# A change to a kernel

A Trainium2 kernel in raw Bass for eight cores. Each change is traced through the code before it is run; then its result is given, and at the end why.

## The inputs

From the reference program:

~~~python
kernel_name = 'mk_cond_seq_d1_seqx_r2_6d04ed'
~~~

The reference program's inputs, by name, type and shape, before any split over the cores:

~~~text
x: float32 [16, 512, 512]
cond_1024: float32 [16, 512]
L0_cond_ln1_w: float32 [512]
L0_cond_ln1_b: float32 [512]
L0_cond_ln2_w: float32 [512]
L0_cond_ln2_b: float32 [512]
L0_cond_wq: float32 [512, 512]
L0_cond_bq: float32 [512]
L0_cond_wk: float32 [512, 512]
L0_cond_bk: float32 [512]
L0_cond_wv: float32 [512, 512]
L0_cond_bv: float32 [512]
L0_cond_wo: float32 [512, 512]
L0_cond_bo: float32 [512]
L0_cond_wt_attn: float32 [512, 1024]
L0_cond_bt_attn: float32 [1024]
L0_cond_wt_ffn: float32 [512, 1024]
L0_cond_bt_ffn: float32 [1024]
L0_cond_w1: float32 [512, 2048]
L0_cond_b1: float32 [2048]
L0_cond_w2: float32 [2048, 512]
L0_cond_b2: float32 [512]
~~~

## The kernel

This version passes the check below. Parts that the changes do not touch are left out, as marked.

~~~python
from contextlib import ExitStack
import concourse.bass as bass
from concourse import mybir
ALU = mybir.AluOpType
ACT = mybir.ActivationFunctionType
AX = mybir.AxisListType
F32 = mybir.dt.float32
F32R = mybir.dt.float32r
P = 128
HI, LO = 0, 1
PASSES = [(HI, HI), (HI, LO), (LO, HI)]
Q_LO, Q_HI, K_HI, K_LO = range(4)
STACK_PARTS = [slice(Q_HI, K_HI + 1), slice(Q_LO, K_HI + 1, 2), slice(Q_HI, K_LO + 1, 2)]
EPS = 1e-5
DMA = 16
VECS = ("ln1_w", "ln1_b", "ln2_w", "ln2_b", "bq", "bk", "bv", "bt_attn", "bt_ffn", "b1")
def r(ap):
    return ap.bitcast(F32R)
def wait(eng, sem, value):
    if value > 0:
        eng.wait_ge(sem, value)
def conditioned_layer(nc, x, condT_in, vecs, wq, wk, wv, wo, bo, wt_attn, wt_ffn, w1, w2, b2, out):
    NB, T, D = x.shape
    KF = w1.shape[0]
    HD = 32
    NH = D // HD
    TT = T // P
    KD = D // P
    HG = P // HD
    NG = NH // HG
    RING = 8
    SUB = 4
    VW = 2 * HD + 1
    HALF = D // 2
    SCALE = float(HD) ** -0.5
# ... lines 36 to 42 left out
    place = [(nc.sbuf_base + 63) // 64 * 64]
    def at(name, shape, offset):
        return nc.alloc_sbuf_tensor_at(name, shape, F32, offset=offset)
    def take(n_bytes):
        offset = place[0]
        place[0] += (n_bytes + 63) // 64 * 64
        assert place[0] <= nc.sbuf_usable_end
        return offset
    def sb(name, shape):
        n = 4
        for s in shape[1:]:
            n *= s
        return at(name, shape, take(n))
    ident = sb("ident", [P, P])
# ... lines 57 to 69 left out
    xnT_place = take(2 * KD * T * 4)
    xnT = at("xnT", [P, 2, KD, T], xnT_place)
    staging = sb("staging", [P, 4, T])
# ... lines 73 to 75 left out
    W_BYTES, FRING, RAW = 2 * KD * D * 4, 5, 4
    AHEAD = 3
# ... lines 78 to 85 left out
    TILE = T * 4
    p_place, pf_place, halves_place, attnT_place = take(8 * TILE), take(4 * TILE), take(4 * TILE), take(8 * TILE)
    p_hi = at("p_hi", [P, 4, T], p_place)
    p_lo = at("p_lo", [P, 4, T], p_place + 4 * TILE)
    p_full = at("p_full", [P, 4, T], pf_place)
    u_place = take(2 * TILE)
    u_sb = at("u_sb", [VW, 2, T], u_place)
    rows = at("rows", [P, 2, T], u_place)
    ROW = 96
    halves = at("halves", [P, 2, 2, T], halves_place)
    third_halves = at("third_halves", [P, 2, T], qkv_place + (FRING - 1) * 2 * D * 4)
    attnT = at("attnT", [P, 2, NG, T], attnT_place)
    wt_raw = [[at(f"wt_raw_attn{h}", [P, KD, D], p_place + h * 4 * TILE) for h in range(2)],
              [at(f"wt_raw_ffn{h}", [P, KD, D], xnT_place + (1 - h) * 4 * TILE) for h in range(2)]]
    w_raw = {"k": at("w_raw_k", [P, 2, KD, HALF], pf_place), "q": at("w_raw_q", [P, 2, KD, HALF], halves_place),
             "v": at("w_raw_v", [P, 2, KD, HALF], xnT_place), "o": at("w_raw_o", [P, 2, KD, HALF], p_place + 4 * TILE)}
    t_rows = [[at(f"t_rows_attn{h}", [NB, D], attnT_place + h * TILE) for h in range(2)], [xt, xt]]
    staging_second = at("staging_second", [P, 4, T], xnT_place + 4 * TILE)
    sums = sb("sums", [HG * 16, T // 16])
    recips = sb("recips", [HG * 16, 3, T // 16])
# ... lines 106 to 108 left out
    stack_place = take(2 * RING * T * 4)
    stack = at("stack", [P, 2, RING, T], stack_place)
    xt_second = at("xt_second", [P, T], stack_place)
    f_mod = at("f_mod", [P, KD, T], stack_place)
# ... lines 113 to 117 left out
    with ExitStack() as whole:
        def sem(name):
            return whole.enter_context(nc.semaphore(name))
        st_pair, s_pair = (whole.enter_context(nc.psum_tensor(f"{name}_pair", [P, 2, 512], F32)) for name in ("st", "s"))
        ps = [pair[:, e, :] for pair in (st_pair, s_pair) for e in range(2)]
        ps += [whole.enter_context(nc.psum_tensor(f"ps{i}", [P, 512], F32)) for i in range(4, 8)]
        ST, S, G, TR, U = ps[0:2], ps[2:4], ps[4:6], ps[6], ps[7]
        ACC, HB, TB = ps[0:4], ps[4:6], ps[6:8]
# ... lines 126 to 130 left out
        t_ready, t_copied, t_turned = sem("t_ready"), sem("t_copied"), sem("t_turned")
# ... lines 132 to 137 left out
        qk_ready, qk_hi, qk_lo = sem("qk_ready"), sem("qk_hi"), sem("qk_lo")
        stack_landed = [sem(f"stack_landed{i}") for i in range(RING)]
# ... lines 140 to 161 left out
        W_PIECES = [("k", 0), ("q", 0), ("v", 0), ("k", 1), ("q", 1), ("v", 1), ("o", 0), ("o", 1)]
        W_FIRST = 2
        W_SPLIT_AT = {36: ("v", 0), 41: ("k", 1), 45: ("q", 1), 46: ("v", 1), 51: ("o", 0), 54: ("o", 1)}
        def whole_slot(t):
            return [SUB * t + s for s in range(SUB)]
        UNITS = [("k", 0, 2, whole_slot(0)), ("q", 0, 2, whole_slot(1)), ("v", 0, 2, whole_slot(2)),
                 ("k", 0, 3, whole_slot(3)), ("q", 0, 3, whole_slot(4)), ("v", 0, 3, whole_slot(5)),
                 ("o", -1, 0, [24, 25, 27]), ("o", -1, 1, [28, 30, 31]), ("o", -1, 2, [33, 34, 36]),
                 ("o", -1, 3, [37, 38, 40]), ("k", 1, 0, whole_slot(9)), ("q", 1, 0, whole_slot(10)),
                 ("v", 1, 0, whole_slot(11)), ("k", 1, 1, whole_slot(12)), ("q", 1, 1, whole_slot(13)),
                 ("v", 1, 1, [55, 57, 59, 60])]
        SPREAD = [[0, 1, 3, 4], [5, 6, 8, 9], [11, 12, 14, 15], [16, 17, 18, 19], [20, 22, 23, 24], [26, 28, 30, 31]]
        FIRST = {("v", 0): [44, 44, 45, 45], ("k", 1): [46] * SUB, ("q", 1): [48, 48, 50, 51], ("v", 1): [52, 53, 54, 55]}
        def unit_slots(b, i):
            kind, _, n, slots = UNITS[i]
            if b == 0 and i < len(SPREAD):
                return SPREAD[i]
            return FIRST.get((kind, n), slots) if b == -1 else slots
        def evacuated_at(b, i):
            kind, rel, n, _ = UNITS[i]
            if b == -1 and n == 1 and kind in "kq":
                return 47 if kind == "k" else 52
            if (kind, rel, n) == ("k", 1, 1):
                return 53
            if (kind, rel, n) == ("k", 0, 3) and b:
                return 18
            return unit_slots(b, i)[-1] + 1
        TURNS = sorted([(36 if t == 8 else SUB * t + 1, "neg", (t + 2) // NH, (t + 2) % NH // 2) for t in range(0, NH, 2)]
# ... lines 190 to 192 left out
        ATTN_AT = [{37: (0, 0), 51: (0, 1)}, {3: (-1, 2), 18: (-1, 3), 47: (0, 0), 54: (0, 1)}]
        RECIP_AT = {23: (0, 0), 39: (0, 1), 55: (0, 2), 7: (-1, 3)}
        STACK_LATE = {45: [(1, 0)], 47: [(1, 1)], 48: [(1, 2)], 49: [(1, 3)], 57: [(1, 4)], 58: [(1, 5)], 60: [(1, 6)]}
        STACK_AT = {-1: {45: [(1, 0)], 47: [(1, 1)], 48: [(1, 2)], 49: [(1, 3)],
                         54: [(1, 4)], 56: [(1, 5)], 60: [(1, 6)], 62: [(1, 7)]},
                    0: STACK_LATE | {12: [(0, 8)], 13: [(0, 9)], 14: [(0, 10)], 16: [(0, 11)],
                                     26: [(0, 12)], 27: [(0, 13)], 29: [(0, 14)], 32: [(0, 15)]},
                    1: {0: [(0, 7)], 10: [(0, 8)], 11: [(0, 9)], 13: [(0, 10)], 16: [(0, 11)],
                        26: [(0, 12)], 27: [(0, 13)], 29: [(0, 14)], 32: [(0, 15)]}}
        WARM_UP = 10
        BIAS_AT = {9: 0, 10: 1}
        STEPS = NB * KF
        FIRST_PIECES = 2 * AHEAD
        FW_LOAD_AT = {40: 0, 41: 1, 42: 2, 43: 3, 53: 4, 60: 5, 61: 6}
        FW_SPLIT_AT = {52: 0, 57: 2, 58: 1, 60: 3, 62: 4}
        FIRST_ORDER = [0, 2, 1, 3, 4, 5]
        UP_AT = {55: (0, [0]), 56: (0, [1]), 57: (0, [2]), 59: (0, [3]),
                 60: (1, [0]), 61: (1, [1]), 62: (1, [2]), 63: (1, [3])}
        F_LAG = 1
        ATTN_STEP, RECIP_STEP, SPREAD_STEP = {1: 2, 3: 3}, 1, 2
        O_STEP = {4 + n: n for n in range(TT)}
        RES_STEP = {5 + n: n for n in range(TT)}
        STATS_STEP = {6 + n: n for n in range(TT)}
        TURN_STEP = {10 + f: f for f in range(KD)}
        DONE_STEP = {KF + 1: 0, STEPS: 1}
        WT_LOAD_AT = {(-1, 50): 1, (0, 5): 0}
        CONDITION_AT = {(-1, 58): (1, 0), (-1, 59): (1, 1), (-1, 61): (1, 2), (-1, 62): (1, 3),
                        (0, 10): (0, 0), (0, 11): (0, 1), (0, 12): (0, 2), (0, 13): (0, 3)}
        T_COPY_AT, T_TURN_AT, MODULATION_AT = {(-1, 63): 1, (0, 14): 0}, {(0, 2): 1, (0, 15): 0}, {(0, 3): "scale", (0, 16): "shift"}
        T_BANKS = [[ps[4], ps[5]], [TR, U]]
        MOD_BANK = [[ps[7][:, 0:KD * NB], ps[6][:, 0:KD * NB]], [TR[:, 0:KD * NB]] * 2]
        POOL_KT = [(), ()]
        ADD_HALVES_AT = {27: (0, 0), 43: (0, 1), 59: (0, 2), 11: (-1, 3)}
        MOMENTS_AT, ROWS_AT = 15, {16: 0, 17: 1, 19: 2, 20: 3}
        RESID_AT = {3: 0, 7: 1, 13: 2, 17: 3}
        MOMENTS2_AT, ROWS2_AT = 44, [47, 47, 48, 48]
        UNMAXED = NH * NB - 4
        def halves_for(bb, g):
            return third_halves if (bb, g) == (NB - 1, 2) else halves[:, g % 2]
        def f_bank(f):
            return TR if f % 2 == 0 else G[1]
        def staging_for(bb, g):
            return staging_second if (bb, g) == (0, 1) else staging
        def s_banks(bb, pair):
            first = bb == 0 and pair < SUB * HG // 2
            return (ST, st_pair) if first and pair % 2 == 0 else (S, s_pair)
        def u_bank(head):
            return S[0] if head >= UNMAXED and head % 2 == 0 else U
        def splits_on_pool(n):
            return n % SUB in POOL_KT[n // 64]
        def pair_split(eng, m):
            wait(eng, split_dve, m + 1)
            wait(eng, split_pool, sum(splits_on_pool(n) for n in range(2 * m + 2)))
        def unit_index(kind, b, n):
            if kind in "qk":
                return 2 * KD * b + 2 * n + (kind == "q")
            return 4 * b + n
        def bank_freed(b, i):
            freed = {"k": qk_lo, "q": qk_lo, "v": v_lo, "o": res_done}
            j, back = i - 2, 0
            while True:
                if j < 0:
                    j, back = j + len(UNITS), back + 1
                kind, rel, n, _ = UNITS[j]
                if b - back < -1:
                    return freed[kind], 0
                if not 0 <= b - back + rel < NB:
                    j -= 2
                    continue
                return freed[kind], unit_index(kind, b - back + rel, n) + 1
# ... lines 263 to 275 left out
        def passes(one_pass):
            for b in range(-1, NB):
                one_pass(b, {rel for rel in (-1, 0, 1) if 0 <= b + rel < NB})
        def lagging(tau, lag):
            u = tau - lag
            return (0 if u >= 0 else -1), (u % 64) // SUB, u % SUB
        def weights_split(eng, n, h):
            i = W_PIECES.index((n, h))
            if i < W_FIRST:
                eng.wait_ge(w_lo_first, i + 1)
            else:
                eng.wait_ge(w_lo_done, i + 1 - W_FIRST)
        def first_order(part):
            early = [(part, j) for j, (a, _) in enumerate(PASSES) if a == HI]
            late = [(k, j) for k in range(KD) for j, (a, _) in enumerate(PASSES) if a == LO]
            return early + late * (part == KD - 1)
        def fw_split(eng, j):
            if j < FIRST_PIECES:
                wait(eng, fw_lo_first, FIRST_ORDER.index(j) + 1)
            else:
                wait(eng, fw_lo, j + 1 - FIRST_PIECES)
        def fw_piece(j):
            i, words = j // 2, raw[:, j % RAW, :]
            if j % 2 == 0:
                return w1_ring[:, i % FRING, HI], w1_ring[:, i % FRING, LO], words.rearrange("p (k n) -> p k n", k=KD)
            return w2_ring[:, i % FRING, HI], w2_ring[:, i % FRING, LO], words
        def w_piece(n, h):
            c = slice(h * HALF, (h + 1) * HALF)
            return w_at[n][:, HI, :, c], w_at[n][:, LO, :, c], w_raw[n][:, h]
        def out_projection(pe, bank, n, part):
            for m in range(4 * part, 4 * part + 4):
                g, j = m // 3, m % 3
                a, c = PASSES[j]
                last = pe.matmul(bank[:], r(attnT[:, a, g, n * P:(n + 1) * P]), r(w_o[:, c, g, :]),
                                 start=(m == 0), stop=(m == 11))
            return last
        def downs(eng, n):
            if n <= 0:
                return
            b, c = divmod(n, KF)
            if c == 0:
                wait(eng, acc_ready, TT * b)
            else:
                wait(eng, down_done, (KF - 1) * b + c)
        with nc.Block() as block:
            @block.tensor
            def _(pe):
                def condition(i, h, k):
                    if k % 2 == 0:
                        pe.wait_ge(wt_landed[i][h][k // 2], DMA)
                    last = pe.matmul(T_BANKS[i][h][0:NB, :], condT[:, k, :], wt_raw[i][h][:, k, :],
                                     start=(k == 0), stop=(k == KD - 1))
                    if k == KD - 1:
                        last.then_inc(t_ready, 1)
                def turn_condition(i, h):
                    pe.wait_ge(t_copied, 2 * i + 2 - h)
                    for k in range(KD):
                        last = pe.transpose(MOD_BANK[i][h][:, k * NB:(k + 1) * NB], t_rows[i][h][0:NB, k * P:(k + 1) * P],
                                            ident[0:NB, 0:NB])
                    last.then_inc(t_turned, 1)
                def project(b, i, part):
                    kind, rel, n, subs = UNITS[i]
                    bank, bb = G[i % 2], b + rel
                    if part == 0:
                        wait(pe, *bank_freed(b, i))
                        if (bb, n) == (0, 0) and kind in "qk":
                            pe.wait_ge(w_hi_done, W_PIECES.index((kind, 0)) + 1)
                        elif bb == 0:
                            for h in ((0, 1) if kind == "o" else (n // 2,)):
                                weights_split(pe, kind, h)
                    if kind in "qk":
                        if kind == "k" and n == 0:
                            wait(pe, xn_lo, KD * bb + part + 1)
                        order = [(k, j) for k, j in first_order(part)] if (bb, n) == (0, 0) else [(part, j) for j in range(3)]
                        for k, j in order:
                            a, c = PASSES[j]
                            if (bb, n, k, a) == (0, 0, 0, LO):
                                weights_split(pe, kind, 0)
                            last = pe.matmul(bank[:], r(w_at[kind][:, a, k, n * P:(n + 1) * P]),
                                             r(lnT[bb][:, c, k, :]), start=(part == 0 and (k, j) == order[0]),
                                             stop=(part == KD - 1 and (k, j) == order[-1]))
                        if part == KD - 1:
                            last.then_inc(qk_ready, 1)
                    elif kind == "v":
                        half, tile = n // 2, 2 * (n % 2) + part // 2
                        o = bank[:, (part // 2) * HALF:(part // 2 + 1) * HALF]
                        for k in (2 * (part % 2), 2 * (part % 2) + 1):
                            for j, (a, c) in enumerate(PASSES):
                                last = pe.matmul(o, r(lnT[bb][:, a, k, tile * P:(tile + 1) * P]),
                                                 r(w_at["v"][:, c, k, half * HALF:(half + 1) * HALF]),
# ... lines 366 to 374 left out
                def attend(b, live, tau):
                    rel, h, kt0 = lagging(tau, 4)
                    for kt in (kt0, kt0 + 1) if rel in live else ():
                        n = 64 * (b + rel) + SUB * h + kt
                        pair_split(pe, n // 2)
                        if n == 0:
                            wait(pe, mod_done, 1)
                            wait(pe, t_copied, 3)
                        if kt == 0:
                            last_heads = NH * (b + rel) + h >= UNMAXED
# ... lines 385 to 391 left out
                        pe.matmul(u_bank(NH * (b + rel) + h)[0:VW, :], r(v_op[:, kt, h, :]), r(p_lo[:, kt, :]),
                                  start=False, stop=(kt == TT - 1)).then_inc(av_done, 1)
                def up(i, parts=range(KD)):
                    b, c = i // KF, i % KF
                    if parts[0] == 0:
# ... lines 397 to 401 left out
                        fw_split(pe, 2 * i)
                    for k in parts:
                        if c == 0:
                            wait(pe, fn_lo, KD * b + k + 1)
                        for j, (a, d) in enumerate(PASSES):
                            last = pe.matmul(HB[i % 2][:], r(w1_ring[:, i % FRING, a, k, :]), r(fnT[b][:, d, k, :]),
                                             start=(k == 0 and j == 0), stop=(k == KD - 1 and j == 2))
                    if parts[-1] == KD - 1:
                        last.then_inc(h_ready, 1)
                def spread_recips(bb, g):
                    wait(pe, recip_row_landed, 2 * DMA * (NG * bb + g + 1))
                    pe.matmul(TR[:], r(head_ones[ROW:ROW + 2 * HG, :]), r(rows[ROW:ROW + 2 * HG, 1, :]),
                              start=True, stop=True).then_inc(recip_spread, 1)
                def one_pass(b, live):
                    if b == 0:
                        pe.wait_ge(ones_done, 2)
                        pe.wait_ge(head_ones_step, 4)
                    for tau in range(64):
                        t, s = tau // SUB, tau % SUB
                        if 0 in live and tau % 2 == 0:
# ... lines 422 to 426 left out
                            for e in range(2):
                                pe.matmul(ST[e][:], r(stack[0:97, 1, t % RING, (s + e) * P:(s + e + 1) * P]),
                                          r(stack[0:97, 0, t % RING, :]), start=True, stop=True).then_inc(st_ready, 1)
                        if tau % 2 == 0:
                            attend(b, live, tau)
                        rel, h = (t + 4) // NH, (t + 4) % NH
                        if rel in live and tau % 2 == 0:
                            pair = (SUB * h + s) // 2
                            wait(pe, max_done, 32 * (b + rel) + pair - (b == -1))
                            if s == 0:
                                wait(pe, stack_landed[h % RING], 3 * DMA * (2 * (b + rel) + h // RING + 1))
                            for e in range(2):
                                pe.matmul(s_banks(b + rel, pair)[0][e][:], r(stack[0:96, 0, h % RING, (s + e) * P:(s + e + 1) * P]),
                                          r(stack[0:96, 1, h % RING, :]), start=True, stop=True).then_inc(s_ready, 1)
                        for i, (_, rel, _, _) in enumerate(UNITS):
                            for part, slot in enumerate(unit_slots(b, i)):
                                if slot == tau and rel in live:
                                    project(b, i, part)
                        for i, (when, kind, rel, n) in enumerate(TURNS):
                            if when != tau or rel not in live or (kind == "x" and b == -1):
                                continue
                            if kind == "neg":
# ... lines 449 to 454 left out
                                pe.transpose(TR[0:2 * TT, 0:P], neg_max[:, n % 2].rearrange("p h q -> p (h q)"),
                                             ident[:]).then_inc(neg_turned, 1)
                            elif kind == "recip":
                                wait(pe, *turn_bank_freed(b, i))
# ... lines 459 to 477 left out
                        if (b, tau) in T_TURN_AT:
                            if T_TURN_AT[b, tau] == 1:
                                pe.wait_ge(neg_copied, 2)
                            turn_condition(1, T_TURN_AT[b, tau])
                        if b == NB - 1 and tau in UP_AT:
                            up(*UP_AT[tau])
                pe.wait_ge(ident_done, 1)
                for _ in range(WARM_UP):
                    pe.matmul(ps[7][:, 0:P], ident[:], ident[:], start=True, stop=True)
                pe.wait_ge(cond_landed, DMA)
                for k in range(KD):
                    condition(0, 1, k)
                pe.wait_ge(z_done, 2)
                for f in range(KD):
                    for q in range(2):
                        pe.transpose(ps[f][:, q * P:(q + 1) * P], xz[:, q, f * P:(f + 1) * P], ident[:])
                for k in range(KD):
                    condition(0, 0, k)
                    if k == 1:
                        turn_condition(0, 1)
                pe.wait_ge(z_done, TT)
                for f in range(KD):
                    for q in range(2, TT):
                        last = pe.transpose(ps[f][:, q * P:(q + 1) * P], xz[:, q, f * P:(f + 1) * P], ident[:])
                    last.then_inc(x_turned, 1)
                    if f == 2:
                        turn_condition(0, 0)
                passes(one_pass)
                def down(i):
                    b, c = i // KF, i % KF
                    wait(pe, hid_lo, i + 1)
                    fw_split(pe, 2 * i + 1)
                    if i == 0:
                        wait(pe, full_done, 32 * NB)
                        wait(pe, max_done, 32 * NB)
                        wait(pe, u_copied, NH * NB - 1)
                    for q in range(TT):
                        if c == 0 and b:
                            wait(pe, acc_read, TT * (b - 1) + q + 1)
                        for j, (a, d) in enumerate(PASSES):
                            last = pe.matmul(ACC[q][:], r(hid[:, 2 * (i % 2) + a, q * P:(q + 1) * P]),
                                             r(w2_ring[:, i % FRING, d, :]), start=(c == 0 and j == 0),
                                             stop=(c == KF - 1 and j == 2))
                        if c == KF - 1:
                            last.then_inc(acc_ready, 1)
                    if c < KF - 1:
                        last.then_inc(down_done, 1)
# ... lines 525 to 555 left out
            def _(act):
                def round_weight(n, h):
                    hi, _, words = w_piece(n, h)
                    act.wait_ge(w_landed[n, h], DMA)
                    act.activation(r(hi), words, ACT.Copy).then_inc(w_hi_done, 1)
                def round_fw(j):
                    hi, _, words = fw_piece(j)
                    act.wait_ge(fw_landed[j % RAW], DMA * (j // RAW + 1))
                    if j % 2 == 0:
                        wait(act, h_ready, j // 2 - FRING + 1)
                    else:
                        downs(act, j // 2 - FRING + 1)
                    if j == 2 * (FRING - 1):
                        wait(act, attn_lo, NG + 3)
                    act.activation(r(hi), words, ACT.Copy).then_inc(fw_hi, 1)
                def copy_condition(i, h):
                    act.wait_ge(t_ready, 2 * i + 2 - h)
                    if i:
                        act.wait_ge(xn_lo, KD)
                        act.wait_ge(t_turned, 3 - h)
                    act.activation(t_rows[i][h][0:NB, :], T_BANKS[i][h][0:NB, :], ACT.Copy).then_inc(t_copied, 1)
                def evacuate(b, i):
                    kind, rel, n, _ = UNITS[i]
                    bank, bb = G[i % 2], b + rel
                    if kind in "qk":
                        wait(act, qk_ready, unit_index(kind, bb, n) + 1)
                        if kind == "k":
                            for j in range(HG):
                                if (bb, n) == (0, 2):
                                    wait(act, stack_landed[j], 3 * DMA)
                                if (bb, n) != (0, 1):
                                    wait(act, stack_landed[(n + 1) % 2 * HG + j], 3 * DMA * (2 * bb + (n + 1) // 2))
                        part, bias = (K_HI, col["bk"]) if kind == "k" else (Q_HI, col["bq"])
                        act.activation(r(staging_for(bb, n)[:, part, :]), bank[:], ACT.Identity,
# ... lines 590 to 596 left out
                def copy_u(bb, h):
                    wait(act, av_done, 64 * bb + SUB * h + 4)
                    wait(act, halves_landed[h % 2], 2 * DMA * (8 * bb + h // 2))
                    wait(act, sum_landed[h % 2], DMA * (8 * bb + h // 2))
                    act.activation(u_sb[:, h % 2, :], u_bank(NH * bb + h)[0:VW, :], ACT.Copy).then_inc(u_copied, 1)
                def attention_hi(bb, g):
                    wait(act, normed, NG * bb + g + 1)
                    wait(act, o_ready, 4 * bb)
                    if bb == 0 and g == 0:
                        act.wait_ge(qk_ready, 2 * KD)
                        act.wait_ge(v_ready, 4)
                    act.activation(r(attnT[:, HI, g, :]), halves_for(bb, g)[:, 0, :], ACT.Identity,
                                   bias=vec[:, col["bv"] + g:col["bv"] + g + 1]).then_inc(attn_hi, 1)
                def modulate_second(b, f, bank):
                    wait(act, f_turned, KD * b + f + 1)
                    wait(act, st_ready, 64 * NB - 16)
                    act.activation(f_mod[:, f, :], bank[:], ACT.Identity, bias=mod[:, 1, 1, f, b:b + 1],
                                   scale=mod[:, 1, 0, f, b:b + 1]).then_inc(ft_copied, 1)
                def one_pass(b, live):
                    if b == 0:
                        act.wait_ge(w_lo_done, len(W_PIECES) - W_FIRST)
                    for tau in range(64):
# ... lines 619 to 646 left out
                        if s == 2:
                            rel, h = (0, t - 1) if t >= 1 else (-1, NH - 1)
                            if rel in live:
                                copy_u(b + rel, h)
                        if (b, tau) in T_COPY_AT:
                            copy_condition(1, T_COPY_AT[b, tau])
                        if b == -1 and tau in W_SPLIT_AT:
                            round_weight(*W_SPLIT_AT[tau])
                        for i, (kind, rel, _, _) in enumerate(UNITS):
                            if evacuated_at(b, i) == tau and rel in live and kind != "o":
                                evacuate(b, i)
                        if b >= 0 and tau in ATTN_AT[b]:
                            rel, g = ATTN_AT[b][tau]
                            attention_hi(b + rel, g)
                def modulate_first(f):
                    act.wait_ge(x_turned, f + 1)
                    act.wait_ge(mod_done, 1)
                    wait(act, xn_lo, f - 1)
                    act.activation((xt, xt_second)[f % 2][:], ps[f][:], ACT.Identity, bias=mod[:, 0, 1, f, 0:1],
                                   scale=mod[:, 0, 0, f, 0:1]).then_inc(xt_copied, 1)
# ... lines 667 to 692 left out
            def _(dve):
                def modulation(i, part):
                    w, b, t = col["ln%d_w" % (i + 1)], col["ln%d_b" % (i + 1)], col[("bt_attn", "bt_ffn")[i]]
                    def over_batch(c):
                        return vec[:, c:c + KD].unsqueeze(2).broadcast_to([P, KD, NB])
# ... lines 698 to 711 left out
                def split_first_weight(n, count):
                    hi, lo, words = w_piece(n, 0)
                    dve.wait_ge(w_hi_done, count)
                    dve.tensor_tensor(r(lo), words, hi, ALU.subtract).then_inc(w_lo_first, 1)
                def split_fw(j):
                    hi, lo, words = fw_piece(j)
                    dve.wait_ge(fw_hi, j + 1 - FIRST_PIECES)
                    dve.tensor_tensor(r(lo), words, hi, ALU.subtract).then_inc(fw_lo, 1)
                def split_first_fw(j):
                    hi, lo, words = fw_piece(j)
                    dve.wait_ge(fw_landed[j % RAW], DMA * (j // RAW + 1))
                    dve.tensor_copy(r(hi), words).then_inc(fw_hi_first, 1)
                    dve.wait_ge(fw_hi_first, FIRST_ORDER.index(j) + 1)
                    dve.tensor_tensor(r(lo), words, hi, ALU.subtract).then_inc(fw_lo_first, 1)
                def split_turned(hi_done, lo_done, to, b, f, tile):
                    dve.tensor_copy(r(to[:, HI, f, :]), tile[:]).then_inc(hi_done, 1)
                    wait(dve, hi_done, KD * b + f + 1)
                    dve.tensor_tensor(r(to[:, LO, f, :]), tile[:], to[:, HI, f, :], ALU.subtract).then_inc(lo_done, 1)
                def residual(bb, n, bank):
                    wait(dve, o_ready, TT * bb + n + 1)
                    wait(dve, resid_ready, TT * bb + n + 1)
                    dve.tensor_tensor(res[bb][:, n, :], bank[:], res[bb][:, n, :], ALU.add).then_inc(res_done, 1)
                def second_stats(bb, n):
                    wait(dve, res_done, TT * bb + n + 1)
                    if n == 0:
                        wait(dve, z_done, TT * NB)
                        wait(dve, fz_done, TT * bb)
                    dve.bn_stats(stats[:, n, :], res[bb][:, n, :]).then_inc(fstats_done, 1)
                def second_moments(bb, n):
                    wait(dve, fstats_done, TT * bb + n + 1)
                    dve.bn_aggr(mean_var[:, n, :], stats[:, n, :]).then_inc(fmv_done, 1)
                def evacuate(b, i):
                    kind, rel, n, _ = UNITS[i]
                    bank, bb = G[i % 2], b + rel
                    if kind in "qk":
# ... lines 747 to 749 left out
                        dve.scalar_tensor_tensor(r(to[:, lo, :]), bank[:], vec[:, bias + n:bias + n + 1],
                                                 to[:, hi, :], ALU.add, ALU.subtract).then_inc(qk_lo, 1)
                    elif kind == "v":
                        wait(dve, v_hi, 4 * bb + n + 1)
                        k, h = 2 * (n % 2), 8 * (n // 2)
                        dve.tensor_tensor(r(v_op[:, k:k + 2, h:h + 8, HD:2 * HD]),
                                          bank[:].rearrange("p (k h e) -> p k h e", k=2, h=8),
                                          v_op[:, k:k + 2, h:h + 8, 0:HD], ALU.subtract).then_inc(v_lo, 1)
                    else:
                        residual(bb, n, bank)
                def split_probabilities(b, live, tau):
                    rel, h, kt = lagging(tau, 2)
                    n = 64 * (b + rel) + SUB * h + kt
                    if rel in live and tau % 2 == 0:
                        mine = slice(kt, kt + 2 - splits_on_pool(n + 1))
                        wait(dve, exp_done, n // 2 + 1)
                        dve.tensor_tensor(r(p_lo[:, mine, :]), p_full[:, mine, :], p_hi[:, mine, :],
                                          ALU.subtract).then_inc(split_dve, 1)
                def reciprocals(bb, g):
                    for i in range(2):
                        wait(dve, sum_landed[i], DMA * (8 * bb + 2 * g + 2))
                    wait(dve, recip_done, NG * bb + g)
                    dve.reciprocal(recips[:, 0, :], sums[:]).then_inc(recip_full, 1)
                def normalise(bb, g):
                    wait(dve, recip_spread, NG * bb + g + 1)
                    wait(dve, halves_added, NG * bb + g + 1)
                    a = halves_for(bb, g)[:, 0, :]
                    dve.tensor_tensor(a, TR[:], a, ALU.mult).then_inc(normed, 1)
                def attention_lo(bb, g):
                    wait(dve, attn_hi, NG * bb + g + 1)
                    dve.scalar_tensor_tensor(r(attnT[:, LO, g, :]), halves_for(bb, g)[:, 0, :],
                                             vec[:, col["bv"] + g:col["bv"] + g + 1], attnT[:, HI, g, :],
                                             ALU.add, ALU.subtract).then_inc(attn_lo, 1)
                def one_pass(b, live):
                    for tau in range(64):
# ... lines 785 to 790 left out
                        if rel in live and tau % 2 == 0:
# ... lines 792 to 795 left out
                            dve.tensor_reduce(neg_max[:, h // 2 % 2, h % 2, s:s + 2], s_banks(bb, (SUB * h + s) // 2)[1][:], AX.X,
                                              ALU.max, negate=True).then_inc(max_done, 1)
                        if 1 in live and b >= 0 and tau in (6, 8, 10, 12):
                            i = (tau - 6) // 2
# ... lines 800 to 837 left out
                        for i, slot in enumerate(ROWS2_AT):
                            if b != NB - 1 or slot != tau:
                                continue
                            if i == 0:
                                dve.wait_ge(frstd_done, 1)
                                for h in range(NH - HG, NH):
                                    wait(dve, stack_landed[h % RING], 3 * DMA * 2 * NB)
                            dve.tensor_scalar(zrows[:, i, :], res[0][:, i, :], neg_mean[:, i:i + 1], rstd[:, i:i + 1],
                                              ALU.add, ALU.mult).then_inc(fz_done, 1)
# ... lines 847 to 911 left out
            def _(pool):
                def moments(bb, sems, nth):
                    mv, moments, rs = sems
                    wait(pool, mv, TT * (bb + 1))
                    pool.tensor_scalar(neg_mean[:], mean_var[:, :, 0], -1.0, 0.0, ALU.mult, ALU.add).then_inc(moments, 1)
                    pool.tensor_scalar(var_eps[:], mean_var[:, :, 1], EPS, 1.0, ALU.add, ALU.mult).then_inc(moments, 1)
                    wait(pool, moments, 2 * nth)
                    pool.tensor_tensor(rstd[:], var_eps[:], minus_half[:], ALU.pow).then_inc(rs, 1)
                    wait(pool, rs, nth)
                FIRST_NORM, SECOND_NORM = (mv_done, moments_done, rstd_done), (fmv_done, fmoments_done, frstd_done)
                def normal_rows(i, rows_in, rows_out, z):
                    pool.tensor_scalar(rows_out[:, i, :], rows_in[:, i, :], neg_mean[:, i:i + 1], rstd[:, i:i + 1],
                                       ALU.add, ALU.mult).then_inc(z, 1)
                def second_rows(bb, i):
                    if i == 0:
                        for h in range(NH - HG, NH):
                            wait(pool, stack_landed[h % RING], 3 * DMA * 2 * NB)
                        wait(pool, f_turned, KD * bb)
                    normal_rows(i, res[bb], zrows, fz_done)
                def residual_bias(bb, i):
                    if i == 0:
                        pool.wait_ge(resid_landed, DMA * (bb + 1))
                        pool.wait_ge(bias_landed, 2 * DMA)
                    pool.tensor_tensor(res[bb][:, i, :], res[bb][:, i, :], bo_b[:], ALU.add).then_inc(resid_ready, 1)
                def add_b2(bb, i):
                    wait(pool, fz_done, TT * bb + i + 1)
                    pool.tensor_tensor(res[bb][:, i, :], res[bb][:, i, :], b2_b[:], ALU.add).then_inc(b2_added, 1)
                def split_probabilities(b, live, tau):
                    rel, h, kt = lagging(tau, 1)
                    n = 64 * (b + rel) + SUB * h + kt
                    if rel in live and splits_on_pool(n):
                        wait(pool, exp_done, n // 2 + 1)
                        pool.tensor_tensor(r(p_lo[:, kt, :]), p_full[:, kt, :], p_hi[:, kt, :],
                                           ALU.subtract).then_inc(split_pool, 1)
                def split_weight(n, h):
                    hi, lo, words = w_piece(n, h)
                    pool.wait_ge(w_hi_done, W_PIECES.index((n, h)) + 1)
                    pool.tensor_tensor(r(lo), words, hi, ALU.subtract).then_inc(w_lo_done, 1)
                def split_recips(bb, g):
                    wait(pool, recip_full, NG * bb + g + 1)
                    wait(pool, recip_row_landed, 2 * DMA * (NG * bb + g))
                    pool.tensor_copy(r(recips[:, 1, :]), recips[:, 0, :]).then_inc(recip_hi, 1)
                    wait(pool, recip_hi, NG * bb + g + 1)
                    pool.tensor_tensor(r(recips[:, 2, :]), recips[:, 0, :], recips[:, 1, :],
                                       ALU.subtract).then_inc(recip_done, 1)
                def add_halves(bb, g):
                    for i in range(2):
                        wait(pool, halves_landed[i], 2 * DMA * (8 * bb + 2 * g + 2))
                    a = halves_for(bb, g)[:, 0, :]
                    pool.tensor_tensor(a, a, halves_for(bb, g)[:, 1, :], ALU.add).then_inc(halves_added, 1)
                pool.memset(ident[:], 0.0).then_inc(ident_zero, 1)
                pool.wait_ge(ident_zero, 1)
                pool.affine_select(out=ident[:], in_=ident[:], compare_op=ALU.not_equal, fill=1.0, base=0,
# ... lines 965 to 972 left out
                pool.wait_ge(half_done, 1)
                pool.memset(stack[96:97, 1, :, :], 1.0).then_inc(ones_done, 1)
                pool.wait_ge(ones_done, 1)
                pool.memset(v_op[:, :, :, 2 * HD:VW], 1.0).then_inc(ones_done, 1)
                pool.wait_ge(ones_done, 2)
                for half in range(2):
# ... lines 979 to 1014 left out
            def _(sp):
                def heads_out(bb, h):
                    j, g = h % HG, h // HG
                    wait(sp, u_copied, NH * bb + h + 1)
                    wait(sp, recip_done, NG * bb + g)
                    sp.dma_start(sums[16 * j:16 * j + 16, :], u_sb[2 * HD:VW, h % 2, :]).then_inc(sum_landed[h % 2], DMA)
                    if j == 0 and (bb, g) == (NB - 1, 2):
                        wait(sp, qk_ready, 2 * KD * NB)
# ... lines 1023 to 1025 left out
                    for c in range(2):
                        sp.dma_start(halves_for(bb, g)[HD * j:HD * (j + 1), c, :],
                                     u_sb[HD * c:HD * (c + 1), h % 2, :]).then_inc(halves_landed[h % 2], DMA)
                def load_condition_pair(i, weight, h, pair):
                    k = 2 * pair
                    sp.dma_start(wt_raw[i][h][:, k:k + 2], weight[h, :, k:k + 2]).then_inc(wt_landed[i][h][pair], DMA)
                def load_condition(i, weight, h):
                    for pair in range(2):
                        load_condition_pair(i, weight, h, pair)
                def load_weight(n, h):
                    sp.dma_start(w_raw[n][:, h], W_IN[n][h]).then_inc(w_landed[n, h], DMA)
                def recip_rows(bb, g):
                    wait(sp, recip_done, NG * bb + g + 1)
                    wait(sp, recip_spread, NG * bb + g)
                    for part in range(2):
                        sp.dma_start(rows[ROW + HG * part:ROW + HG * (part + 1), 1, :],
                                     recips[:, 1 + part, :]).then_inc(recip_row_landed, DMA)
                def load_fw(j):
                    i, c = j // 2, j // 2 % KF
                    if j >= RAW:
                        fw_split(sp, j - RAW)
                    words = raw[:, j % RAW, :]
                    if j % 2 == 0:
                        sp.dma_start(words.rearrange("p (k n) -> p k n", k=KD), w1[c]).then_inc(fw_landed[j % RAW], DMA)
                    else:
                        sp.dma_start(words, w2[c * P:(c + 1) * P, :]).then_inc(fw_landed[j % RAW], DMA)
                def store(b):
                    for q in range(TT):
                        wait(sp, acc_read, TT * b + q + 1)
                        sp.dma_start(out_v[b, :, q, :], res[b][:, q, :]).then_inc(out_stored, DMA)
                def one_pass(b, live):
                    for tau in range(64):
# ... lines 1058 to 1064 left out
                        for when, kind, rel, n in TURNS:
                            if kind == "neg" and when + 2 == tau and rel in live:
                                bb = b + rel
                                wait(sp, neg_copied, 8 * bb + n + 1)
                                h = 2 * n % RING
                                sp.dma_start(stack[96:97, 0, h:h + 2, :].rearrange("a h t -> a (h t)"), rows[ROW:ROW + 2 * TT, 0, n % 2 * P:(n % 2 + 1) * P]
                                             ).then_inc(neg_landed[n % 2], DMA)
                        for rel, h in STACK_AT[b].get(tau, ()):
                            if rel not in live:
                                continue
                            bb, g, j = b + rel, h // HG, h % HG
                            wait(sp, qk_lo, 2 * KD * bb + 2 * g + 2)
                            wait(sp, st_ready, 64 * bb + SUB * (h - RING) + 4)
                            for i, parts in enumerate(STACK_PARTS):
                                sp.dma_start(stack[HD * i:HD * (i + 1), :, h % RING, :],
                                             staging_for(bb, g)[HD * j:HD * (j + 1), parts, :]).then_inc(stack_landed[h % RING], DMA)
                        if (b, tau) in WT_LOAD_AT:
                            if WT_LOAD_AT[b, tau]:
                                weights_split(sp, "v", 1)
                            else:
                                for h in range(HG, 2 * HG):
                                    wait(sp, stack_landed[h], 3 * DMA)
                            load_condition(1, wt_ffn, WT_LOAD_AT[b, tau])
                        if b == 0 and tau in BIAS_AT:
                            to, bias = ((bo_b, bo), (b2_b, b2))[BIAS_AT[tau]]
                            sp.dma_start(to[:], bias.rearrange("(a d) -> a d", a=1).partition_broadcast(P)).then_inc(bias_landed, DMA)
# ... lines 1091 to 1096 left out
                        if b == NB - 1 and tau in FW_LOAD_AT:
                            if FW_LOAD_AT[tau] == 0:
                                wait(sp, qk_ready, 2 * KD * NB)
                                wait(sp, v_ready, 4 * NB)
                            load_fw(FW_LOAD_AT[tau])
                sp.dma_start(condT[:], condT_in).then_inc(cond_landed, DMA)
                for i in range(2):
                    load_condition_pair(0, wt_attn, 1, i)
                    sp.dma_start(xz[:, 2 * i:2 * i + 2, :], x_v[0, :, 2 * i:2 * i + 2, :]).then_inc(x0_landed[i], DMA)
                W_IN = {"k": wk, "q": wq, "v": wv, "o": wo}
                sp.dma_start(vec[:], vecs).then_inc(vec_landed, DMA)
                load_condition(0, wt_attn, 0)
                for n, h in W_PIECES:
                    if n == "o" and h == 0:
                        sp.wait_ge(t_ready, 1)
                    load_weight(n, h)
# ... lines 1113 to 1130 left out
CORES = 8
def build_program(shapes):
    nc = bass.Bass("TRN2", target_bir_lowering=False)
    args = [nc.dram_tensor(name, shape, F32, kind="ExternalInput").ap() for name, shape in shapes.items()]
    args.append(nc.dram_tensor("layer_out", shapes["x_part"], F32, kind="ExternalOutput").ap())
    conditioned_layer(nc, *args)
    return nc
def kernel(**inputs):
# ... lines 1139 to 1142 left out
    D = x.shape[2]
    n = x.shape[0] // CORES
    def halves_of(w):
        return np.ascontiguousarray(w.reshape(D // P, P, 2, w.shape[1] // 2).transpose(2, 1, 0, 3))
# ... lines 1147 to 1155 left out
    for core in range(CORES):
# ... lines 1157 to 1164 left out
~~~

## The check

Each version is built for the chip and then run in the instruction-level simulator with its race detector on. The run must end, and the outputs must be finite and agree with the reference within bounds. A version can fail by a data race, a semaphore race, a deadlock, NaN or inf, wrong values, a read of memory that it has not written, or a refusal by the build. The simulator fills memory that was never written with NaN and refuses most reads of bytes that still belong to an earlier tile.

## Change 1, to the kernel above

~~~diff
--- before.py
+++ after.py
@@ -96,7 +96,7 @@
     third_halves = at("third_halves", [P, 2, T], qkv_place + (FRING - 1) * 2 * D * 4)
     attnT = at("attnT", [P, 2, NG, T], attnT_place)
     wt_raw = [[at(f"wt_raw_attn{h}", [P, KD, D], p_place + h * 4 * TILE) for h in range(2)],
-              [at(f"wt_raw_ffn{h}", [P, KD, D], xnT_place + (1 - h) * 4 * TILE) for h in range(2)]]
+              [at(f"wt_raw_ffn{h}", [P, KD, D], (xnT_place + 4 * TILE, p_place)[h]) for h in range(2)]]
     w_raw = {"k": at("w_raw_k", [P, 2, KD, HALF], pf_place), "q": at("w_raw_q", [P, 2, KD, HALF], halves_place),
              "v": at("w_raw_v", [P, 2, KD, HALF], xnT_place), "o": at("w_raw_o", [P, 2, KD, HALF], p_place + 4 * TILE)}
     t_rows = [[at(f"t_rows_attn{h}", [NB, D], attnT_place + h * TILE) for h in range(2)], [xt, xt]]
@@ -170,7 +170,7 @@
                  ("o", -1, 3, [37, 38, 40]), ("k", 1, 0, whole_slot(9)), ("q", 1, 0, whole_slot(10)),
                  ("v", 1, 0, whole_slot(11)), ("k", 1, 1, whole_slot(12)), ("q", 1, 1, whole_slot(13)),
                  ("v", 1, 1, [55, 57, 59, 60])]
-        SPREAD = [[0, 1, 3, 4], [5, 6, 8, 9], [11, 12, 14, 15], [16, 17, 18, 19], [20, 22, 23, 24], [26, 28, 30, 31]]
+        SPREAD = [[0, 1, 3, 4], [5, 6, 8, 9], [14, 15, 16, 17], [17, 18, 19, 20], [21, 22, 23, 24], [26, 28, 30, 31]]
         FIRST = {("v", 0): [44, 44, 45, 45], ("k", 1): [46] * SUB, ("q", 1): [48, 48, 50, 51], ("v", 1): [52, 53, 54, 55]}
         def unit_slots(b, i):
             kind, _, n, slots = UNITS[i]
@@ -196,10 +196,11 @@
         STACK_AT = {-1: {45: [(1, 0)], 47: [(1, 1)], 48: [(1, 2)], 49: [(1, 3)],
                          54: [(1, 4)], 56: [(1, 5)], 60: [(1, 6)], 62: [(1, 7)]},
                     0: STACK_LATE | {12: [(0, 8)], 13: [(0, 9)], 14: [(0, 10)], 16: [(0, 11)],
-                                     26: [(0, 12)], 27: [(0, 13)], 29: [(0, 14)], 32: [(0, 15)]},
+                                     27: [(0, 12)], 28: [(0, 13)], 30: [(0, 14)], 32: [(0, 15)]},
                     1: {0: [(0, 7)], 10: [(0, 8)], 11: [(0, 9)], 13: [(0, 10)], 16: [(0, 11)],
                         26: [(0, 12)], 27: [(0, 13)], 29: [(0, 14)], 32: [(0, 15)]}}
         WARM_UP = 10
+        KEEP_WARM = (6, 8)
         BIAS_AT = {9: 0, 10: 1}
         STEPS = NB * KF
         FIRST_PIECES = 2 * AHEAD
@@ -216,6 +217,7 @@
         TURN_STEP = {10 + f: f for f in range(KD)}
         DONE_STEP = {KF + 1: 0, STEPS: 1}
         WT_LOAD_AT = {(-1, 50): 1, (0, 5): 0}
+        ACT_STACKS = {(0, 2), (0, 3)}
         CONDITION_AT = {(-1, 58): (1, 0), (-1, 59): (1, 1), (-1, 61): (1, 2), (-1, 62): (1, 3),
                         (0, 10): (0, 0), (0, 11): (0, 1), (0, 12): (0, 2), (0, 13): (0, 3)}
         T_COPY_AT, T_TURN_AT, MODULATION_AT = {(-1, 63): 1, (0, 14): 0}, {(0, 2): 1, (0, 15): 0}, {(0, 3): "scale", (0, 16): "shift"}
@@ -338,7 +340,7 @@
                     bank, bb = G[i % 2], b + rel
                     if part == 0:
                         wait(pe, *bank_freed(b, i))
-                        if (bb, n) == (0, 0) and kind in "qk":
+                        if (kind, bb, n) == ("q", 0, 0):
                             pe.wait_ge(w_hi_done, W_PIECES.index((kind, 0)) + 1)
                         elif bb == 0:
                             for h in ((0, 1) if kind == "o" else (n // 2,)):
@@ -346,10 +348,11 @@
                     if kind in "qk":
                         if kind == "k" and n == 0:
                             wait(pe, xn_lo, KD * bb + part + 1)
-                        order = [(k, j) for k, j in first_order(part)] if (bb, n) == (0, 0) else [(part, j) for j in range(3)]
+                        held_back = (kind, bb, n) == ("q", 0, 0)
+                        order = first_order(part) if held_back else [(part, j) for j in range(3)]
                         for k, j in order:
                             a, c = PASSES[j]
-                            if (bb, n, k, a) == (0, 0, 0, LO):
+                            if held_back and (k, a) == (0, LO):
                                 weights_split(pe, kind, 0)
                             last = pe.matmul(bank[:], r(w_at[kind][:, a, k, n * P:(n + 1) * P]),
                                              r(lnT[bb][:, c, k, :]), start=(part == 0 and (k, j) == order[0]),
@@ -408,6 +411,11 @@
                                              start=(k == 0 and j == 0), stop=(k == KD - 1 and j == 2))
                     if parts[-1] == KD - 1:
                         last.then_inc(h_ready, 1)
+                def stay_warm(i):
+                    if i == 1:
+                        pe.wait_ge(t_copied, 2)
+                    for _ in range(KEEP_WARM[i]):
+                        pe.matmul(ps[4 + i][:, 0:P], ident[:], ident[:], start=True, stop=True)
                 def spread_recips(bb, g):
                     wait(pe, recip_row_landed, 2 * DMA * (NG * bb + g + 1))
                     pe.matmul(TR[:], r(head_ones[ROW:ROW + 2 * HG, :]), r(rows[ROW:ROW + 2 * HG, 1, :]),
@@ -485,23 +493,28 @@
                 for _ in range(WARM_UP):
                     pe.matmul(ps[7][:, 0:P], ident[:], ident[:], start=True, stop=True)
                 pe.wait_ge(cond_landed, DMA)
-                for k in range(KD):
-                    condition(0, 1, k)
+                condition(0, 1, 0)
+                condition(0, 1, 1)
                 pe.wait_ge(z_done, 2)
                 for f in range(KD):
                     for q in range(2):
                         pe.transpose(ps[f][:, q * P:(q + 1) * P], xz[:, q, f * P:(f + 1) * P], ident[:])
-                for k in range(KD):
-                    condition(0, 0, k)
-                    if k == 1:
-                        turn_condition(0, 1)
+                condition(0, 1, 2)
+                condition(0, 1, 3)
+                stay_warm(0)
+                condition(0, 0, 0)
+                condition(0, 0, 1)
+                turn_condition(0, 1)
+                condition(0, 0, 2)
+                condition(0, 0, 3)
                 pe.wait_ge(z_done, TT)
                 for f in range(KD):
                     for q in range(2, TT):
                         last = pe.transpose(ps[f][:, q * P:(q + 1) * P], xz[:, q, f * P:(f + 1) * P], ident[:])
                     last.then_inc(x_turned, 1)
-                    if f == 2:
+                    if f == 1:
                         turn_condition(0, 0)
+                stay_warm(1)
                 passes(one_pass)
                 def down(i):
                     b, c = i // KF, i % KF
@@ -650,6 +663,12 @@
                                 copy_u(b + rel, h)
                         if (b, tau) in T_COPY_AT:
                             copy_condition(1, T_COPY_AT[b, tau])
+                        if b == -1 and tau == 46:
+                            act.wait_ge(qk_lo, 2)
+                            for bb, h in sorted(ACT_STACKS):
+                                for i, parts in enumerate(STACK_PARTS):
+                                    act.dma_start(stack[HD * i:HD * (i + 1), :, h, :],
+                                                  staging[HD * h:HD * (h + 1), parts, :]).then_inc(stack_landed[h], DMA)
                         if b == -1 and tau in W_SPLIT_AT:
                             round_weight(*W_SPLIT_AT[tau])
                         for i, (kind, rel, _, _) in enumerate(UNITS):
@@ -1070,7 +1089,7 @@
                                 sp.dma_start(stack[96:97, 0, h:h + 2, :].rearrange("a h t -> a (h t)"), rows[ROW:ROW + 2 * TT, 0, n % 2 * P:(n % 2 + 1) * P]
                                              ).then_inc(neg_landed[n % 2], DMA)
                         for rel, h in STACK_AT[b].get(tau, ()):
-                            if rel not in live:
+                            if rel not in live or (b + rel, h) in ACT_STACKS:
                                 continue
                             bb, g, j = b + rel, h // HG, h % HG
                             wait(sp, qk_lo, 2 * KD * bb + 2 * g + 2)
@@ -1079,9 +1098,7 @@
                                 sp.dma_start(stack[HD * i:HD * (i + 1), :, h % RING, :],
                                              staging_for(bb, g)[HD * j:HD * (j + 1), parts, :]).then_inc(stack_landed[h % RING], DMA)
                         if (b, tau) in WT_LOAD_AT:
-                            if WT_LOAD_AT[b, tau]:
-                                weights_split(sp, "v", 1)
-                            else:
+                            if WT_LOAD_AT[b, tau] == 0:
                                 for h in range(HG, 2 * HG):
                                     wait(sp, stack_landed[h], 3 * DMA)
                             load_condition(1, wt_ffn, WT_LOAD_AT[b, tau])
@@ -1100,9 +1117,10 @@
                                 wait(sp, v_ready, 4 * NB)
                             load_fw(FW_LOAD_AT[tau])
                 sp.dma_start(condT[:], condT_in).then_inc(cond_landed, DMA)
+                load_condition_pair(0, wt_attn, 1, 0)
                 for i in range(2):
-                    load_condition_pair(0, wt_attn, 1, i)
                     sp.dma_start(xz[:, 2 * i:2 * i + 2, :], x_v[0, :, 2 * i:2 * i + 2, :]).then_inc(x0_landed[i], DMA)
+                load_condition_pair(0, wt_attn, 1, 1)
                 W_IN = {"k": wk, "q": wq, "v": wv, "o": wo}
                 sp.dma_start(vec[:], vecs).then_inc(vec_landed, DMA)
                 load_condition(0, wt_attn, 0)
~~~

### Trace

1. Hunks in order.
 - `wt_raw_ffn1` moves from `xnT_place` to `p_place`; `wt_raw_ffn0` stays at `xnT_place + 4 * TILE`.
 - `SPREAD`: v2, k3 and q3 slots in pass 0 move (banks G[0], G[1], G[0]).
 - `STACK_AT[0]`: heads 12, 13, 14 move to 27, 28, 30.
 - `KEEP_WARM` and `ACT_STACKS` are added.
 - `project`: only q(0,0) keeps the held-back order; k(0,0) waits for its low half first.
 - `stay_warm` adds matmuls into ps[4] and ps[5].
 - PE prologue: the halves of condition(0,1) surround the first transposes; `turn_condition(0, 0)` comes after f == 1.
 - ACT issues the stack DMAs of heads 2 and 3 at (-1, 46); SP skips them.
 - SP drops `weights_split(sp, "v", 1)`; the initial loads are reordered.

2. New place of `wt_raw_ffn1`. With D = T = 512, KD = 4, one tile is [P, 4, 512] fp32 = 8192 bytes, and 4 * TILE = 8192. It covers exactly `p_hi` and the old `wt_raw_attn0`; `w_raw_o` and `p_lo` start at +8192 and are untouched.
 Is `wt_raw_attn0` still being read when SP loads at (-1, 50)? SP's only prologue wait is `t_ready` 1, which does not cover it. But at (-1, 45) SP issues stack (1,0), bb = 0, h = 0, not in `ACT_STACKS`, after `wait(sp, qk_lo, 2 * KD * bb + 2 * g + 2)` = 2. That count follows the q matmuls, which follow condition(0,0) on PE, and matmuls complete in program order. The reads are finished.

3. Other end: is `p_hi` written before condition(1,1) has read? PE reads at (-1, 58), 59, 61, 62, with `wt_landed[1][1]` waits at k = 0 and 2. The last one increments `t_ready` to 3. ACT at (-1, 63) runs `copy_condition(1, 1)`, waiting for `t_ready` 2*1+2-1 = 3. The ST scores which feed exp are issued under `if 0 in live`, so from pass 0 on. The exp lines are left out, but `st_ready` cannot rise in pass -1, and ACT has passed `t_ready` 3 by pass 0. The probability splits write `p_lo`, not `p_hi`.

4. Removed wait. `weights_split(sp, "v", 1)` protected `w_raw_v` at `xnT_place`, which ffn1 no longer touches. ffn0 occupies the next 8192 bytes, shared with `staging_second`, and still waits for `stack_landed[4..7]` 48. Could a later writer of xnT have leaned on the old wait? ACT begins pass 0 with `act.wait_ge(w_lo_done, len(W_PIECES) - W_FIRST)` = 6, so any batch-1 value through ACT follows the v splits. The exact batch-1 writing lines are partly left out.

5. ACT DMAs. At (-1, 46): `act.wait_ge(qk_lo, 2)`, then heads 2 and 3, three DMAs each. Source rows 64:96 and 96:128 of `staging` match j = h, g = 0; slots 2 and 3 match h % RING. HWDGE from ACT is legal, with an SBUF source and destination.
 Can the wait hang? q(0,0) runs at PE slots 40..43 and ACT evacuates it at 44, before 46 in ACT's own order; DVE follows with qk_lo 2. ACT's splits at 41 and 45 also precede. No printed DVE wait before that evacuation needs ACT beyond 46.

6. Semaphore counts of those DMAs. `stack_landed[2]` reaches 48, the value PE waits for at head 2 (3*16*(0+0+1)). The next increments come from SP for head 10, after `st_ready` 4*2+4 = 12, whose matmuls follow PE's 48 wait. No increments mix. Overwriting `staging`: k(0,2) evacuates at (0, 5) after `stack_landed[j]` 3*DMA for j = 0..3, covering ACT's copies. Partitions 0..95 miss the ones row 96. `xt_second` is only slot 0.

7. k(0,0). Part 0 now enters `weights_split(pe, kind, 0)`: `w_lo_first` 1. DVE raises it after `w_hi_done`, so high and low halves are both ready. The order is (part,0),(part,1),(part,2) per part; start is at part 0's first and stop at part 3's third: 12 matmuls in one group. `xn_lo` waits 1..4 remain. For q, `first_order` gives 2 matmuls for parts 0..2, then 2 + 4 = 6: also 12. Could DVE's first split be behind something that needs the k projection? It needs ACT's rounding; the placement line is left out, but xn_lo does not depend on the projection in any printed line.

8. `stay_warm(0)`: six matmuls into ps[4]. T_BANKS[0][0] = ps[4] is used next by condition(0,0), with start=True at k = 0. Group (0,1) sits in ps[5], already closed. No reader of ps[4] exists yet, as `t_ready` 2 comes later.
 `stay_warm(1)`: ps[5] was read by `copy_condition(0, 1)`; `pe.wait_ge(t_copied, 2)` is past both copies. The next user, q(0,0) in G[1] = ps[5], starts fresh. The matmuls with `ident` have the shape of the existing warm-up.

9. Split condition(0,1). Transposes write ps[0..3], so an open group in ps[5] survives; clearing by a first matmul is confined to its bank, as the Trainium skill's page "PSUM — Partial Sum Buffer" states. The half with k = 2 waits for pair 1, which SP issues with no wait ahead of it.
 New ordering: `t_ready` 1 now comes after `z_done` 2. Would z rows 0 and 1 require `t_ready` first? The first normalisation's placement on its engines is left out. Printed `normal_rows` needs only statistics, and the modulation applies after the transposes, so data does not need it. If one engine copied the condition before its z rows it would hang, but no printed line shows this. SP's `t_ready` 1 wait is later than both x loads.

10. `turn_condition(0, 0)` after f == 1 waits `t_copied` 2. ACT's copies need `t_ready` 2, already issued. `modulate_first` waits `mod_done`, itself downstream of the turns, so ACT must copy before modulating. It writes ps[7], not ps[0..3].

11. SPREAD, pass 0: v2 at 14..17, evacuated 18; k3 at 17..20, evacuated 21; q3 at 21..24, evacuated 25; v3 at 26..31.
 At slot 17, v2's last part precedes k3's first by unit order, in different banks.
 bank_freed for k3 is q2's qk_lo 6, evacuated at 10. For q3 it is v_lo 3 from 18, before 21. For v3 it is qk_lo 7 from 21.
 k3's evacuation waits `stack_landed[0..3]` 96, from SP at 12, 13, 14, 16. v2 serves heads 8..15, attended only from about slot 36.

12. Stack heads 12..15 wait qk_lo 8, available from q3 at 25, and `st_ready` 20 for head 12 (PE slot 18). PE needs head 12 at tau 32 (t = 8), SP issues it at 27; head 13 at 28 for 36; head 15 stays at 32. Bank use by the x turns goes through `turn_bank_freed`, which is partly left out; nothing printed conflicts.

13. Weighing: the riskiest new access is the load into `p_place`; it closes on SP's `qk_lo` 2 wait before it and `copy_condition(1, 1)`'s `t_ready` 3 wait before exp. The remaining uncertainty is the unseen prologue order behind `z_done`. The forecast is a pass.

Verdict before the run: it passes the check (chance of passing: 82 in 100).

### Result

The version passed the check. It also gave the right result on a Trainium2 chip.

## Why change 1 passed

A near version failed with a data race:

~~~text
PsumBankConflict: PSUM bank conflict (core 0): Activation READ(ps5) and the earlier PE WRITE(ps5) both use PSUM bank 5, partitions 0-31, and nothing orders them: the earlier instruction is PE instruction #28 and engine Activation is only synchronized with PE instructions through #22.
Prior Instruction I-131 :  PE Matmult out=[dt.float32@ps5_set:[[512, 128], [1, 128]]] in=[dt.float32@ident_43_set:[[128, 128], [1, 128]], dt.float32@ident_43_set:[[128, 128], [1, 128]]] start_tensor_calc=True stop_tensor_calc=True tile_size=(128, 128) tile_position=(0, 0) 
[cut]
~~~

From that version to this one:

~~~diff
--- before.py
+++ after.py
@@ -416,5 +416,5 @@
                         pe.wait_ge(t_copied, 2)
                     for _ in range(KEEP_WARM[i]):
-                        pe.matmul(ps[5][:, 0:P], ident[:], ident[:], start=True, stop=True)
+                        pe.matmul(ps[4 + i][:, 0:P], ident[:], ident[:], start=True, stop=True)
                 def spread_recips(bb, g):
                     wait(pe, recip_row_landed, 2 * DMA * (NG * bb + g + 1))
~~~

The tightest spot is the bank of the filler matmuls in `stay_warm(0)`. Just before them, `condition(0, 1, 3)` closes its group in `T_BANKS[0][1]`, which is ps[5], and raises `t_ready` to 1. ACT then runs `copy_condition(0, 1)`, which waits only for that count and reads ps[5]. Nothing orders that read against the PE instructions that follow, up to the `t_copied` 1 wait in `turn_condition(0, 1)`, and `stay_warm(0)` lies before that wait.

The near version wrote `ps[5][:, 0:P]` in both calls. Its message names exactly this: Activation READ(ps5) against a PE matmul of `ident` into ps5, with ACT synchronized only through PE instruction #22 and the matmul being #28. Counting PE's matmuls and transposes in order gives 10 warm-up matmuls, 2 for the first half of the condition, 8 transposes and 2 for the second half. So #22 is `condition(0, 1, 3)`, #28 is the last of the six fillers, and the read is `copy_condition(0, 1)`. The fillers could also have overwritten the first 128 columns of the result before it was copied.

Here `ps[4 + i][:, 0:P]` sends call 0 to ps[4], idle until `condition(0, 0, 0)` starts there, on the same engine. Call 1 does use ps[5], but behind `pe.wait_ge(t_copied, 2)`, so both copies are done. The deciding rule, that two engines may not meet in one PSUM bank and quadrant unordered, is in the message and in the Trainium skill's PSUM page.

The move of `wt_raw_ffn1` to `p_place` holds through SP's earlier `qk_lo` 2 wait and ACT's `t_ready` 3 wait.

The trace in hindsight. The forecast was right. Step 8 decided it: ps[4] has no reader yet, and the ps[5] call stands behind `t_copied` 2. It did not spell out that ACT may be reading ps[5] during call 0, which is the near version's fault. Step 11's slot 36 is right: `attend` lags by 4, so head 8 is first attended at tau 4*8 + 4 = 36. Step 9 rested on left-out lines for the order behind `z_done`; the pass settles that doubt, and step 12's doubt about the turns. Steps 3, 4 and 7 also leaned on left-out lines.

To carry over. When filler matmuls are added to keep TensorE busy, check for each call which bank it writes and whether another engine may still be reading that bank's last result without a wait between them.
